# A change to a kernel

A Trainium2 kernel in Tile for eight cores. Each change is traced through the code before it is run; then its result is given, and at the end why.

## The inputs

From the reference program:

~~~python
kernel_name = 'mk_macaron_d1_jaxref_r8_922ee9'
~~~

The reference program's inputs, by name, type and shape, before any split over the cores:

~~~text
L0_attn_x: bfloat16 [8, 512, 128]
L0_attn_w1_w: bfloat16 [128, 128]
L0_attn_w1_b: bfloat16 [128]
L0_attn_v1_w: bfloat16 [128, 128]
L0_attn_v1_b: bfloat16 [128]
L0_attn_w2_w: bfloat16 [128, 128]
L0_attn_w2_b: bfloat16 [128]
L0_attn_conv_w: bfloat16 [128, 1, 3]
L0_attn_A: bfloat16 [128, 16]
L0_attn_B_ssm: bfloat16 [128, 16]
L0_attn_C_ssm: bfloat16 [128, 16]
L0_attn_D_ssm: bfloat16 [128]
L0_ffn_Wr: bfloat16 [8, 128]
L0_ffn_br: bfloat16 [8]
L0_ffn_W1: bfloat16 [8, 512, 128]
L0_ffn_b1: bfloat16 [8, 512]
L0_ffn_W2: bfloat16 [8, 128, 512]
L0_ffn_b2: bfloat16 [8, 128]
L0_ffn_ln_w: bfloat16 [128]
L0_ffn_ln_b: bfloat16 [128]
~~~

## The kernel

This version passes the check below.

~~~python
from contextlib import ExitStack
from concourse import bass, mybir
from concourse.masks import make_identity
ALL = ("core_a", "core_b", "hbm")
AF = mybir.ActivationFunctionType
OP = mybir.AluOpType
AX = mybir.AxisListType
BF = mybir.dt.bfloat16
F32 = mybir.dt.float32
R = 2
NS = 16
K = 512 // R
KA = 127
def input_shard_spec():
    return {"L0_attn_x": (ALL, None, None)}
def kernel(tc, ins, outs):
    nc = tc.nc
    V, S, G, T = nc.vector, nc.scalar, nc.gpsimd, nc.tensor
    I = {k[3:]: v for k, v in ins.items()}
    out = outs[0]
    ctx = ExitStack()
    cp = ctx.enter_context(tc.tile_pool(name="const", bufs=1))
    wp = ctx.enter_context(tc.tile_pool(name="work", bufs=2))
    hp = ctx.enter_context(tc.tile_pool(name="hbuf", bufs=4))
    ps_h = ctx.enter_context(tc.tile_pool(name="ps_h", bufs=3, space=bass.MemoryType.PSUM))
    ps_y = ctx.enter_context(tc.tile_pool(name="ps_y", bufs=2, space=bass.MemoryType.PSUM))
    ps_m = ctx.enter_context(tc.tile_pool(name="ps_m", bufs=1, space=bass.MemoryType.PSUM))
    def psm(shape, dt, tag="g"):
        return ps_m.tile(shape, dt, name="pm_" + tag, tag="pm_" + tag)
    def const(name, shape, dt=BF):
        return cp.tile(shape, dt, name=name)
    x_bf = const("x_bf", [128, 4, 128])
    w1n = const("w1n", [128, 8, 4, 128])
    w2n = const("w2n", [128, 8, 512])
    b1n = const("b1n", [8, 512])
    wrn = const("wrn", [8, 128])
    wrm = const("wrm", [8, 128])
    b2 = const("b2", [8, 128])
    lnw, lnb = const("lnw", [128, 128]), const("lnb", [128, 128])
    sw1, sv1, sw2 = (const(n, [128, 128]) for n in ("sw1", "sv1", "sw2"))
    sw1m, sv1m = const("sw1m", [128, 128]), const("sv1m", [128, 128])
    kc = const("kc", [128, 3])
    abc = const("abc", [128, 3, NS])
    dss = const("dss", [128, 1])
    w2b = const("w2b", [1, 128])
    W1, W2 = I["ffn_W1"], I["ffn_W2"]
    def ld1(q, a, b):
        q.dma_start(out=w1n[:, a:b], in_=W1[a:b].rearrange("e (p j) h -> p e (j h)", j=4))
    def ld2(q, a, b):
        q.dma_start(out=w2n[:, a:b], in_=W2[a:b].rearrange("e h f -> h e f"))
    sy, sc = nc.sync, nc.scalar
    xs = I["attn_x"][:].rearrange("b (t p) d -> p (b t) d", p=128)
    sy.dma_start(out=x_bf[:, 0, :], in_=xs[:, 0, :])
    ld1(sc, 0, 1)
    sy.dma_start(out=x_bf[:, 1:4, :], in_=xs[:, 1:4, :])
    sc.dma_start(out=b1n[:], in_=I["ffn_b1"][:])
    ld2(sy, 0, 1)
    ld1(sc, 1, 2)
    sy.dma_start(out=wrn[:], in_=I["ffn_Wr"][:])
    sc.dma_start(out=wrm[:, 127:128], in_=I["ffn_br"][:].unsqueeze(1))
    ld2(sy, 1, 2)
    ld1(sy, 2, 4)
    ld2(sy, 2, 4)
    sy.dma_start(out=b2[:], in_=I["ffn_b2"][:])
    ld1(sy, 4, 6)
    ld2(sy, 4, 6)
    ld1(sy, 6, 8)
    ld2(sy, 6, 8)
    sy.dma_start(out=lnw[:], in_=I["ffn_ln_w"][:].partition_broadcast(128))
    sy.dma_start(out=lnb[:], in_=I["ffn_ln_b"][:].partition_broadcast(128))
    for i, k in enumerate("ABC"):
        sy.dma_start(out=abc[:, i, :], in_=I["attn_A" if k == "A" else f"attn_{k}_ssm"][:])
    sy.dma_start(out=dss[:], in_=I["attn_D_ssm"][:].unsqueeze(1))
    sy.dma_start(out=kc[:], in_=I["attn_conv_w"][:].rearrange("c o k -> c (o k)"))
    sy.dma_start(out=sw1[:], in_=I["attn_w1_w"][:])
    sy.dma_start(out=sw1m[:, 127:128], in_=I["attn_w1_b"][:].unsqueeze(1))
    sy.dma_start(out=sv1[:], in_=I["attn_v1_w"][:])
    sy.dma_start(out=sv1m[:, 127:128], in_=I["attn_v1_b"][:].unsqueeze(1))
    sy.dma_start(out=sw2[:], in_=I["attn_w2_w"][:])
    sy.dma_start(out=w2b[:], in_=I["attn_w2_b"][:].unsqueeze(0))
    ident = const("ident", [128, 128])
    make_identity(nc, ident[:])
    mhalf = const("mhalf", [128, 4, 1], F32)
    G.memset(mhalf[:], -0.5)
    ones1 = const("ones1", [1, 128])
    G.memset(ones1[:], 1.0)
    warm = const("warm", [128, 512])
    G.memset(warm[:], 0.0)
    xnb = [const(f"xnb{i}", [128, 4, 128]) for i in range(3)]
    for t in xnb:
        G.memset(t[:, :, 127:128], 1.0)
    xn2T = const("xn2T", [128, 514])
    G.memset(xn2T[:, 0:1], 0.0)
    G.memset(xn2T[:, 513:514], 0.0)
    xnT = [const("xn1T", [128, 512]), xn2T[:, 1:513], const("xn3T", [128, 512])]
    res = const("res", [128, 128])
    G.memset(res[:, 127:128], -1.0)
    G.tensor_copy(out=res[:, 0:127], in_=ident[:, 0:127])
    G.affine_select(out=res[:], in_=res[:], compare_op=OP.is_ge, fill=0.0, base=126, pattern=[[0, 128]], channel_multiplier=-1)
    def fold(eng, dst, src, mid):
        shape = list(dst.shape[:-1]) + [127]
        eng.tensor_sub(out=dst[..., 0:127], in0=src[..., 0:127], in1=src[..., 127:128].to_broadcast(shape))
    w1m = const("w1m", [128, 8, 4, 128])
    w1T = const("w1T", [128, 8, 4, 128])
    w2T = const("w2T", [128, 8, 4, 128])
    wrT = const("wrT", [128, 8])
    def prep_router():
        fold(V, wrm[:], wrn[:], ())
        p = psm([128, 8], BF)
        T.transpose(p[:], wrm[:], ident[0:8, 0:8])
        V.tensor_copy(out=wrT[:], in_=p[:])
    def prep_b1():
        p = psm([128, 4, 8], BF)
        for j in range(4):
            T.transpose(p[:, j, :], b1n[:, j::4], ident[0:8, 0:8])
        V.tensor_copy(out=w1m[:, :, :, 127], in_=p[:].rearrange("p j e -> p e j"))
    def prep_expert(e):
        fold(V if e < 2 else G, w1m[:, e], w1n[:, e], ())
        p = psm([128, 8, 128], BF, "uv"[e % 2])
        for j in range(4):
            T.transpose(p[:, j, :], w1m[:, e, j, :], ident[:])
        for j in range(4):
            T.transpose(p[:, 4 + j, :], w2n[:, e, j::4], ident[:])
        S.copy(out=w1T[:, e], in_=p[:, 0:4, :])
        V.tensor_scalar_mul(out=w2T[:, e], in0=p[:, 4:8, :], scalar1=0.5)
    def stats(src, eps, nm):
        st = wp.tile([128, 6], F32, name="st_" + nm, tag="st_" + nm)
        mv = wp.tile([128, 2], F32, name="mv_" + nm, tag="mv_" + nm)
        rs = wp.tile([128, 1], F32, name="rs_" + nm, tag="rs_" + nm)
        V.bn_stats(out=st[:], in_=src)
        V.bn_aggr(out=mv[:], in_=st[:])
        V.tensor_scalar_add(out=mv[:, 1:2], in0=mv[:, 1:2], scalar1=eps)
        G.tensor_tensor(out=rs[:], in0=mv[:, 1:2], in1=mhalf[:, 0, :], op=OP.pow)
        return mv, rs
    def norm_T(src, t, k, eng):
        mv, rs = stats(src[:, t, :], 1e-5, "a")
        eng.tensor_scalar(out=xnb[k][:, t, 0:127], in0=src[:, t, 0:127], scalar1=mv[:, 0:1], scalar2=rs[:], op0=OP.subtract, op1=OP.mult)
        pt = psm([128, 128], BF)
        T.transpose(pt[:], xnb[k][:, t, :], ident[:])
        S.copy(out=xnT[k][:, t * 128:(t + 1) * 128], in_=pt[:])
    def gates(XT):
        lp = psm([128, 8], F32)
        T.matmul(lp[:], XT, wrT[:], start=True, stop=True)
        mx = wp.tile([128, 8], F32, name="mx")
        V.max(out=mx[:], in_=lp[:])
        ms = wp.tile([128, 1], F32, name="ms")
        V.tensor_add(out=ms[:], in0=mx[:, 0:1], in1=mx[:, 1:2])
        mk = wp.tile([128, 8], F32, name="mk")
        V.tensor_scalar(out=mk[:], in0=lp[:], scalar1=mx[:, 1:2], scalar2=None, op0=OP.is_ge)
        ar = wp.tile([128, 8], F32, name="ar")
        V.tensor_scalar(out=ar[:], in0=lp[:], scalar1=2.0, scalar2=ms[:], op0=OP.mult, op1=OP.subtract)
        th = wp.tile([128, 8], F32, name="th")
        S.activation(out=th[:], in_=ar[:], func=AF.Tanh, scale=0.5)
        cw = wp.tile([128, 8], F32, name="cw", bufs=4)
        V.scalar_tensor_tensor(out=cw[:], in0=th[:], scalar=1.0, in1=mk[:], op0=OP.add, op1=OP.mult)
        cwb = wp.tile([128, 8], BF, name="cwb")
        V.scalar_tensor_tensor(out=cwb[:], in0=th[:], scalar=1.0, in1=mk[:], op0=OP.add, op1=OP.mult)
        pc = psm([8, 128], BF)
        T.transpose(pc[:], cwb[:], ident[:])
        cwT = wp.tile([8, 128], BF, name="cwT")
        V.tensor_copy(out=cwT[:], in_=pc[:])
        pb = psm([128, 128], F32)
        T.matmul(pb[:], XT, res[:], start=True, stop=False)
        T.matmul(pb[:], cwT[:], b2h[:], start=False, stop=True)
        acc = wp.tile([128, 128], F32, name="acc", bufs=4)
        S.copy(out=acc[:], in_=pb[:])
        return cw, acc
    ga = {}
    def pre(src, t, k, eng):
        norm_T(src, t, k, eng)
        ga[k, t] = gates(xnT[k][:, t * 128:(t + 1) * 128])
    def ffn(src, tiles, k, dst, before=None):
        units = [(e, t) for e in range(8) for t in tiles]
        XT = {t: xnT[k][:, t * 128:(t + 1) * 128] for t in tiles}
        hT = {}
        def up(e, t):
            if before and t == tiles[0]:
                before(e)
            h = ps_h.tile([128, 4, 128], F32, name="h", tag="h")
            for j in range(4):
                T.matmul(h[:, j, :], w1T[:, e, j, :], XT[t], start=True, stop=True)
            hT[e, t] = hp.tile([128, 4, 128], BF, name="hT", tag="hT")
            S.activation(out=hT[e, t][:], in_=h[:], func=AF.Gelu)
        def down(e, t):
            cw, acc = ga[k, t]
            y = ps_y.tile([128, 128], F32, name="y", tag="y")
            for j in range(4):
                T.matmul(y[:], hT[e, t][:, j, :], w2T[:, e, j, :], start=(j == 0), stop=(j == 3))
            V.scalar_tensor_tensor(out=acc[:], in0=y[:], scalar=cw[:, e:e + 1], in1=acc[:], op0=OP.mult, op1=OP.add)
        n = len(tiles)
        for u in units[:n]:
            up(*u)
        for i, u in enumerate(units):
            if i + n < len(units):
                up(*units[i + n])
            down(*u)
        for t in tiles:
            cw, acc = ga.pop((k, t))
            mvz, rsz = stats(acc[:], 1e-12, "z")
            xb = wp.tile([128, 128], F32, name="xb")
            G.tensor_add(out=xb[:], in0=lb2[:], in1=src[:, t, :])
            V.scalar_tensor_tensor(out=acc[:], in0=acc[:], scalar=mvz[:, 0:1], in1=lw2[:], op0=OP.subtract, op1=OP.mult)
            V.scalar_tensor_tensor(out=dst(t), in0=acc[:], scalar=rsz[:], in1=xb[:], op0=OP.mult, op1=OP.add)
    wkT = const("wkT", [128, 5, 128])
    dg = const("dg", [128, 3 * NS + 2, 128])
    a2 = const("a2", [128, NS], F32)
    def prep_ssm_coef():
        co = const("co", [128, 3 * NS + 2], F32)
        pw = lambda i: co[:, i * NS:(i + 1) * NS]
        S.activation(out=pw(0), in_=abc[:, 0, :], func=AF.Tanh, scale=0.5)
        V.tensor_scalar(out=pw(0), in0=pw(0), scalar1=0.5, scalar2=0.5, op0=OP.mult, op1=OP.add)
        V.tensor_mul(out=a2[:], in0=pw(0), in1=pw(0))
        V.scalar_tensor_tensor(out=pw(2), in0=abc[:, 1, :], scalar=0.5, in1=abc[:, 2, :], op0=OP.mult, op1=OP.mult)
        V.tensor_mul(out=pw(1), in0=pw(2), in1=pw(0))
        V.tensor_reduce(out=co[:, 48:49], in_=pw(2), axis=AX.X, op=OP.add)
        V.tensor_scalar_mul(out=co[:, 49:50], in0=dss[:], scalar1=0.5)
        V.tensor_add(out=co[:, 48:49], in0=co[:, 48:49], in1=co[:, 49:50])
        for d0, d1 in [(0, 16), (48, 50), (16, 32), (32, 48)]:
            n = d1 - d0
            G.affine_select(out=dg[:, d0:d1, :], in_=co[:, d0:d1].unsqueeze(2).to_broadcast([128, n, 128]), compare_op=OP.is_equal, fill=0.0, base=0, pattern=[[0, n], [-1, 128]], channel_multiplier=1)
    def prep_ssm_w():
        fold(G, sw1m[:], sw1[:], ())
        fold(G, sv1m[:], sv1[:], ())
        kcf = const("kcf", [128, 3], F32)
        V.tensor_copy(out=kcf[:], in_=kc[:])
        p = psm([128, 5, 128], BF, "v")
        for i in range(3):
            wk = wp.tile([128, 128], BF, name="wk", tag="wk", bufs=3)
            V.tensor_scalar_mul(out=wk[:], in0=sw1m[:], scalar1=kcf[:, i:i + 1])
            T.transpose(p[:, i, :], wk[:], ident[:])
        T.transpose(p[:, 3, :], sv1m[:], ident[:])
        T.transpose(p[:, 4, :], sw2[:], ident[:])
        V.tensor_copy(out=wkT[:, 0:4, :], in_=p[:, 0:4, :])
        V.tensor_scalar_mul(out=wkT[:, 4, :], in0=p[:, 4, :], scalar1=0.5)
    DG = lambda i, s: dg[:, i * NS + s, :]
    xc = const("xc", [128, R, K])
    vg = const("vg", [128, 512])
    gt = const("gt", [128, 512])
    hs = const("hs", [128, NS, K + 1])
    G.memset(hs[:, :, 0:1], 0.0)
    def ssm(k0, k1):
        n, nk, t0, t1 = 2 * (k1 - k0), k1 - k0, 2 * k0, 2 * k1
        u = psm([128, n], F32, "u")
        for i in range(3):
            T.matmul(u[:], wkT[:, i, :], xn2T[:, t0 + i:t1 + i], start=(i == 0), stop=(i == 2))
        tu = wp.tile([128, 260], F32, name="tu")
        S.activation(out=tu[:, :n], in_=u[:], func=AF.Tanh, scale=0.5)
        V.scalar_tensor_tensor(out=xc[:, :, k0:k1].rearrange("p i k -> p k i"), in0=tu[:, :n].rearrange("p (k i) -> p k i", i=R), scalar=1.0, in1=u[:].rearrange("p (k i) -> p k i", i=R), op0=OP.add, op1=OP.mult)
        v = psm([128, n], F32, "v")
        T.matmul(v[:], wkT[:, 3, :], xn2T[:, t0 + 1:t1 + 1], start=True, stop=True)
        tv = wp.tile([128, 260], F32, name="tv")
        S.activation(out=tv[:, :n], in_=v[:], func=AF.Tanh, scale=0.5)
        V.scalar_tensor_tensor(out=vg[:, t0:t1], in0=tv[:, :n], scalar=1.0, in1=v[:], op0=OP.add, op1=OP.mult)
        gs = 512 // nk
        groups = [range(s, min(s + gs, NS)) for s in range(0, NS, gs)]
        def push(g):
            u = psm([128, gs, nk], F32, "u")
            for j, s in enumerate(g):
                T.matmul(u[:, j, :], DG(0, s), xc[:, 0, k0:k1], start=True, stop=False)
                T.matmul(u[:, j, :], ident[:], xc[:, 1, k0:k1], start=False, stop=True)
            for j, s in enumerate(g):
                V.tensor_tensor_scan(out=hs[:, s, 1 + k0:1 + k1], data0=a2[:, s:s + 1].to_broadcast([128, nk]), data1=u[:, j, :], initial=hs[:, s, k0:k0 + 1] if k0 else 0.0, op0=OP.mult, op1=OP.add)
        push(groups[0])
        yp = psm([128, R, nk], F32, "v")
        T.matmul(yp[:, 0, :], dg[:, 48, :], xc[:, 0, k0:k1], start=True, stop=False)
        T.matmul(yp[:, 1, :], dg[:, 49, :], xc[:, 1, k0:k1], start=False, stop=False)
        for i, g in enumerate(groups):
            if i + 1 < len(groups):
                push(groups[i + 1])
            for s in g:
                T.matmul(yp[:, 0, :], DG(1, s), hs[:, s, k0:k1], start=False, stop=False)
                T.matmul(yp[:, 1, :], DG(2, s), hs[:, s, 1 + k0:1 + k1], start=False, stop=(s == NS - 1))
        V.tensor_mul(out=gt[:, t0:t1].rearrange("p (k j) -> p k j", j=R), in0=yp[:].rearrange("p j k -> p k j"), in1=vg[:, t0:t1].rearrange("p (k j) -> p k j", j=R))
    def ssm_out(t):
        po = psm([128, 128], F32)
        T.matmul(po[:], gt[:, t * 128:(t + 1) * 128], wkT[:, 4, :], start=True, stop=False)
        T.matmul(po[:], ones1[:], w2b[:], start=False, stop=True)
        V.tensor_add(out=x2[:, t, :], in0=po[:], in1=x1[:, t, :])
    x1 = const("x1", [128, 4, 128], F32)
    x2 = const("x2", [128, 4, 128], F32)
    o = const("o", [128, 4, 128])
    every = [const(f"every{i}", [128, 8, 128]) for i in range(4)]
    S.preload_act_table(AF.Gelu)
    wu = psm([128, 512], F32, "v")
    for i in range(10):
        T.matmul(wu[:], warm[:, 0:128], warm[:], start=True, stop=True)
    norm_T(x_bf, 0, 0, V)
    prep_b1()
    prep_expert(0)
    norm_T(x_bf, 1, 0, V)
    prep_router()
    b2h = const("b2h", [8, 128])
    V.tensor_scalar_mul(out=b2h[:], in0=b2[:], scalar1=0.5)
    def before(e):
        if e < 7:
            prep_expert(e + 1)
        if e == 0:
            for t in range(2):
                ga[0, t] = gates(xnT[0][:, t * 128:(t + 1) * 128])
        if e == 3:
            V.tensor_scalar_mul(out=lw2[:], in0=lnw[:], scalar1=0.5)
            V.tensor_scalar_mul(out=lb2[:], in0=lnb[:], scalar1=0.5)
        if e == 4:
            pre(x_bf, 2, 0, V)
        if e == 5:
            pre(x_bf, 3, 0, V)
        if e == 6:
            prep_ssm_coef()
        if e == 7:
            prep_ssm_w()
    lw2, lb2 = const("lw2", [128, 128], F32), const("lb2", [128, 128], F32)
    X1 = lambda t: x1[:, t, :]
    ffn(x_bf, [0, 1], 0, X1, before)
    norm_T(x1, 0, 1, V)
    norm_T(x1, 1, 1, V)
    ffn(x_bf, [2], 0, X1)
    norm_T(x1, 2, 1, V)
    ffn(x_bf, [3], 0, X1)
    norm_T(x1, 3, 1, V)
    ssm(0, KA)
    ssm_out(0)
    pre(x2, 0, 2, V)
    ssm(KA, K)
    for t in range(1, 4):
        ssm_out(t)
        pre(x2, t, 2, V)
    with tc.collective(replica_groups=[list(range(8))], shared_outs=[t[:] for t in every], sems=len(every)) as cc:
        for t in range(4):
            ffn(x2, [t], 2, lambda t: o[:, t, :])
            cc.remote_dma_broadcast_einops(every[t][:], o[:, t, :], remote_sem=cc.sems[t], repeat="R p f -> S p R f")
        for t in range(4):
            cc.wait_inc(cc.sems[t], 16, acquire=[every[t][:]])
            (sy, sc)[t % 2].dma_start(out=out[:, t * 128:(t + 1) * 128, :].rearrange("r p d -> p r d"), in_=every[t][:])
    ctx.close()
~~~

## The check

Each version is built for the chip and then run in the instruction-level simulator with its race detector on. The run must end, and the outputs must be finite and agree with the reference within bounds. A version can fail by a data race, a semaphore race, a deadlock, NaN or inf, wrong values, a read of memory that it has not written, or a refusal by the build. The simulator fills memory that was never written with NaN and refuses most reads of bytes that still belong to an earlier tile. Tile gives a tile its slot at its first write; tiles of one tag take their slots in the order in which the code first writes them, while other ready work may be reordered; a deadlock over slots is found when the kernel is built.

## Change 1, to the kernel above

~~~diff
--- before.py
+++ after.py
@@ -7,22 +7,24 @@
 AX = mybir.AxisListType
 BF = mybir.dt.bfloat16
 F32 = mybir.dt.float32
-R = 2
 NS = 16
-K = 512 // R
-KA = 127
+PIECES = [(0, 254, 2), (254, 382, 1), (382, 512, 1)]
+DEPTH = 3
 def input_shard_spec():
     return {"L0_attn_x": (ALL, None, None)}
 def kernel(tc, ins, outs):
+    with tc.manual_schedule():
+        body(tc, ins, outs)
+def body(tc, ins, outs):
     nc = tc.nc
     V, S, G, T = nc.vector, nc.scalar, nc.gpsimd, nc.tensor
     I = {k[3:]: v for k, v in ins.items()}
     out = outs[0]
     ctx = ExitStack()
     cp = ctx.enter_context(tc.tile_pool(name="const", bufs=1))
-    wp = ctx.enter_context(tc.tile_pool(name="work", bufs=2))
-    hp = ctx.enter_context(tc.tile_pool(name="hbuf", bufs=4))
-    ps_h = ctx.enter_context(tc.tile_pool(name="ps_h", bufs=3, space=bass.MemoryType.PSUM))
+    wp = ctx.enter_context(tc.tile_pool(name="work", bufs=3))
+    hp = ctx.enter_context(tc.tile_pool(name="hbuf", bufs=DEPTH + 2))
+    ps_h = ctx.enter_context(tc.tile_pool(name="ps_h", bufs=DEPTH, space=bass.MemoryType.PSUM))
     ps_y = ctx.enter_context(tc.tile_pool(name="ps_y", bufs=2, space=bass.MemoryType.PSUM))
     ps_m = ctx.enter_context(tc.tile_pool(name="ps_m", bufs=1, space=bass.MemoryType.PSUM))
     def psm(shape, dt, tag="g"):
@@ -78,26 +80,28 @@
     sy.dma_start(out=sv1m[:, 127:128], in_=I["attn_v1_b"][:].unsqueeze(1))
     sy.dma_start(out=sw2[:], in_=I["attn_w2_w"][:])
     sy.dma_start(out=w2b[:], in_=I["attn_w2_b"][:].unsqueeze(0))
-    ident = const("ident", [128, 128])
-    make_identity(nc, ident[:])
-    mhalf = const("mhalf", [128, 4, 1], F32)
+    warm = const("warm", [128, 512])
+    V.memset(warm[:], 0.0)
+    mhalf = const("mhalf", [128, 1], F32)
     G.memset(mhalf[:], -0.5)
-    ones1 = const("ones1", [1, 128])
-    G.memset(ones1[:], 1.0)
-    warm = const("warm", [128, 512])
-    G.memset(warm[:], 0.0)
     xnb = [const(f"xnb{i}", [128, 4, 128]) for i in range(3)]
     for t in xnb:
         G.memset(t[:, :, 127:128], 1.0)
+    ident = const("ident", [128, 128])
+    make_identity(nc, ident[:])
     xn2T = const("xn2T", [128, 514])
-    G.memset(xn2T[:, 0:1], 0.0)
-    G.memset(xn2T[:, 513:514], 0.0)
     xnT = [const("xn1T", [128, 512]), xn2T[:, 1:513], const("xn3T", [128, 512])]
     res = const("res", [128, 128])
     G.memset(res[:, 127:128], -1.0)
     G.tensor_copy(out=res[:, 0:127], in_=ident[:, 0:127])
     G.affine_select(out=res[:], in_=res[:], compare_op=OP.is_ge, fill=0.0, base=126, pattern=[[0, 128]], channel_multiplier=-1)
-    def fold(eng, dst, src, mid):
+    ones1 = const("ones1", [1, 128])
+    def late_constants():
+        G.memset(ones1[:], 1.0)
+        G.memset(xn2T[:, 0:1], 0.0)
+        G.memset(xn2T[:, 513:514], 0.0)
+        G.memset(hs[0][:, :, 0:1], 0.0)
+    def fold(eng, dst, src):
         shape = list(dst.shape[:-1]) + [127]
         eng.tensor_sub(out=dst[..., 0:127], in0=src[..., 0:127], in1=src[..., 127:128].to_broadcast(shape))
     w1m = const("w1m", [128, 8, 4, 128])
@@ -105,7 +109,7 @@
     w2T = const("w2T", [128, 8, 4, 128])
     wrT = const("wrT", [128, 8])
     def prep_router():
-        fold(V, wrm[:], wrn[:], ())
+        fold(V, wrm[:], wrn[:])
         p = psm([128, 8], BF)
         T.transpose(p[:], wrm[:], ident[0:8, 0:8])
         V.tensor_copy(out=wrT[:], in_=p[:])
@@ -114,8 +118,9 @@
         for j in range(4):
             T.transpose(p[:, j, :], b1n[:, j::4], ident[0:8, 0:8])
         V.tensor_copy(out=w1m[:, :, :, 127], in_=p[:].rearrange("p j e -> p e j"))
+    def fold_expert(e):
+        fold(V if e < 2 else G, w1m[:, e], w1n[:, e])
     def prep_expert(e):
-        fold(V if e < 2 else G, w1m[:, e], w1n[:, e], ())
         p = psm([128, 8, 128], BF, "uv"[e % 2])
         for j in range(4):
             T.transpose(p[:, j, :], w1m[:, e, j, :], ident[:])
@@ -130,205 +135,278 @@
         V.bn_stats(out=st[:], in_=src)
         V.bn_aggr(out=mv[:], in_=st[:])
         V.tensor_scalar_add(out=mv[:, 1:2], in0=mv[:, 1:2], scalar1=eps)
-        G.tensor_tensor(out=rs[:], in0=mv[:, 1:2], in1=mhalf[:, 0, :], op=OP.pow)
+        G.tensor_tensor(out=rs[:], in0=mv[:, 1:2], in1=mhalf[:], op=OP.pow)
         return mv, rs
-    def norm_T(src, t, k, eng):
+    def norm(src, t, k):
         mv, rs = stats(src[:, t, :], 1e-5, "a")
-        eng.tensor_scalar(out=xnb[k][:, t, 0:127], in0=src[:, t, 0:127], scalar1=mv[:, 0:1], scalar2=rs[:], op0=OP.subtract, op1=OP.mult)
+        yield
+        V.tensor_scalar(out=xnb[k][:, t, 0:127], in0=src[:, t, 0:127], scalar1=mv[:, 0:1], scalar2=rs[:], op0=OP.subtract, op1=OP.mult)
         pt = psm([128, 128], BF)
         T.transpose(pt[:], xnb[k][:, t, :], ident[:])
+        yield
         S.copy(out=xnT[k][:, t * 128:(t + 1) * 128], in_=pt[:])
-    def gates(XT):
+        yield
+    ga = {}
+    def gates(t, k):
+        XT = xnT[k][:, t * 128:(t + 1) * 128]
         lp = psm([128, 8], F32)
         T.matmul(lp[:], XT, wrT[:], start=True, stop=True)
         mx = wp.tile([128, 8], F32, name="mx")
         V.max(out=mx[:], in_=lp[:])
         ms = wp.tile([128, 1], F32, name="ms")
         V.tensor_add(out=ms[:], in0=mx[:, 0:1], in1=mx[:, 1:2])
+        ar = wp.tile([128, 8], F32, name="ar")
+        V.tensor_scalar(out=ar[:], in0=lp[:], scalar1=2.0, scalar2=ms[:], op0=OP.mult, op1=OP.subtract)
         mk = wp.tile([128, 8], F32, name="mk")
         V.tensor_scalar(out=mk[:], in0=lp[:], scalar1=mx[:, 1:2], scalar2=None, op0=OP.is_ge)
-        ar = wp.tile([128, 8], F32, name="ar")
-        V.tensor_scalar(out=ar[:], in0=lp[:], scalar1=2.0, scalar2=ms[:], op0=OP.mult, op1=OP.subtract)
         th = wp.tile([128, 8], F32, name="th")
         S.activation(out=th[:], in_=ar[:], func=AF.Tanh, scale=0.5)
-        cw = wp.tile([128, 8], F32, name="cw", bufs=4)
-        V.scalar_tensor_tensor(out=cw[:], in0=th[:], scalar=1.0, in1=mk[:], op0=OP.add, op1=OP.mult)
+        yield
         cwb = wp.tile([128, 8], BF, name="cwb")
         V.scalar_tensor_tensor(out=cwb[:], in0=th[:], scalar=1.0, in1=mk[:], op0=OP.add, op1=OP.mult)
+        cw = wp.tile([128, 8], F32, name="cw", bufs=5)
+        V.scalar_tensor_tensor(out=cw[:], in0=th[:], scalar=1.0, in1=mk[:], op0=OP.add, op1=OP.mult)
         pc = psm([8, 128], BF)
         T.transpose(pc[:], cwb[:], ident[:])
+        yield
         cwT = wp.tile([8, 128], BF, name="cwT")
         V.tensor_copy(out=cwT[:], in_=pc[:])
         pb = psm([128, 128], F32)
         T.matmul(pb[:], XT, res[:], start=True, stop=False)
         T.matmul(pb[:], cwT[:], b2h[:], start=False, stop=True)
-        acc = wp.tile([128, 128], F32, name="acc", bufs=4)
+        yield
+        acc = wp.tile([128, 128], F32, name="acc", bufs=5)
         S.copy(out=acc[:], in_=pb[:])
-        return cw, acc
-    ga = {}
-    def pre(src, t, k, eng):
-        norm_T(src, t, k, eng)
-        ga[k, t] = gates(xnT[k][:, t * 128:(t + 1) * 128])
-    def ffn(src, tiles, k, dst, before=None):
-        units = [(e, t) for e in range(8) for t in tiles]
-        XT = {t: xnT[k][:, t * 128:(t + 1) * 128] for t in tiles}
-        hT = {}
-        def up(e, t):
-            if before and t == tiles[0]:
-                before(e)
-            h = ps_h.tile([128, 4, 128], F32, name="h", tag="h")
-            for j in range(4):
-                T.matmul(h[:, j, :], w1T[:, e, j, :], XT[t], start=True, stop=True)
-            hT[e, t] = hp.tile([128, 4, 128], BF, name="hT", tag="hT")
-            S.activation(out=hT[e, t][:], in_=h[:], func=AF.Gelu)
-        def down(e, t):
-            cw, acc = ga[k, t]
-            y = ps_y.tile([128, 128], F32, name="y", tag="y")
-            for j in range(4):
-                T.matmul(y[:], hT[e, t][:, j, :], w2T[:, e, j, :], start=(j == 0), stop=(j == 3))
-            V.scalar_tensor_tensor(out=acc[:], in0=y[:], scalar=cw[:, e:e + 1], in1=acc[:], op0=OP.mult, op1=OP.add)
-        n = len(tiles)
-        for u in units[:n]:
-            up(*u)
-        for i, u in enumerate(units):
-            if i + n < len(units):
-                up(*units[i + n])
-            down(*u)
-        for t in tiles:
-            cw, acc = ga.pop((k, t))
-            mvz, rsz = stats(acc[:], 1e-12, "z")
-            xb = wp.tile([128, 128], F32, name="xb")
-            G.tensor_add(out=xb[:], in0=lb2[:], in1=src[:, t, :])
-            V.scalar_tensor_tensor(out=acc[:], in0=acc[:], scalar=mvz[:, 0:1], in1=lw2[:], op0=OP.subtract, op1=OP.mult)
-            V.scalar_tensor_tensor(out=dst(t), in0=acc[:], scalar=rsz[:], in1=xb[:], op0=OP.mult, op1=OP.add)
+        ga[k, t] = cw, acc
+        yield
+    def pre(src, t, k):
+        yield from norm(src, t, k)
+        yield from gates(t, k)
+    def post(src, t, k, dst):
+        cw, acc = ga.pop((k, t))
+        mv, rs = stats(acc[:], 1e-12, "z")
+        xb = wp.tile([128, 128], F32, name="xb")
+        G.tensor_add(out=xb[:], in0=lb2[:], in1=src[:, t, :])
+        V.scalar_tensor_tensor(out=acc[:], in0=acc[:], scalar=mv[:, 0:1], in1=lw2[:], op0=OP.subtract, op1=OP.mult)
+        yield
+        V.scalar_tensor_tensor(out=dst, in0=acc[:], scalar=rs[:], in1=xb[:], op0=OP.mult, op1=OP.add)
+        yield
+    hT = {}
+    def up(k, e, t):
+        h = ps_h.tile([128, 4, 128], F32, name="h", tag="h")
+        for j in range(4):
+            T.matmul(h[:, j, :], w1T[:, e, j, :], xnT[k][:, t * 128:(t + 1) * 128], start=True, stop=True)
+        hT[k, e, t] = hp.tile([128, 4, 128], BF, name="hT", tag="hT")
+        S.activation(out=hT[k, e, t][:], in_=h[:], func=AF.Gelu)
+    def down(k, e, t):
+        cw, acc = ga[k, t]
+        y = ps_y.tile([128, 128], F32, name="y", tag="y")
+        hh = hT.pop((k, e, t))
+        for j in range(4):
+            T.matmul(y[:], hh[:, j, :], w2T[:, e, j, :], start=(j == 0), stop=(j == 3))
+        V.scalar_tensor_tensor(out=acc[:], in0=y[:], scalar=cw[:, e:e + 1], in1=acc[:], op0=OP.mult, op1=OP.add)
     wkT = const("wkT", [128, 5, 128])
     dg = const("dg", [128, 3 * NS + 2, 128])
-    a2 = const("a2", [128, NS], F32)
-    def prep_ssm_coef():
-        co = const("co", [128, 3 * NS + 2], F32)
+    aa = const("aa", [128, 2, NS], F32)
+    co = const("co", [128, 3 * NS + 2], F32)
+    def diags(d0, d1):
+        n = d1 - d0
+        G.affine_select(out=dg[:, d0:d1, :], in_=co[:, d0:d1].unsqueeze(2).to_broadcast([128, n, 128]), compare_op=OP.is_equal, fill=0.0, base=0, pattern=[[0, n], [-1, 128]], channel_multiplier=1)
+    def prep_ssm():
         pw = lambda i: co[:, i * NS:(i + 1) * NS]
         S.activation(out=pw(0), in_=abc[:, 0, :], func=AF.Tanh, scale=0.5)
+        kcf = const("kcf", [128, 3], F32)
+        V.tensor_copy(out=kcf[:], in_=kc[:])
+        V.scalar_tensor_tensor(out=pw(2), in0=abc[:, 1, :], scalar=0.5, in1=abc[:, 2, :], op0=OP.mult, op1=OP.mult)
+        V.tensor_scalar_mul(out=co[:, 49:50], in0=dss[:], scalar1=0.5)
+        yield
         V.tensor_scalar(out=pw(0), in0=pw(0), scalar1=0.5, scalar2=0.5, op0=OP.mult, op1=OP.add)
-        V.tensor_mul(out=a2[:], in0=pw(0), in1=pw(0))
-        V.scalar_tensor_tensor(out=pw(2), in0=abc[:, 1, :], scalar=0.5, in1=abc[:, 2, :], op0=OP.mult, op1=OP.mult)
+        V.tensor_copy(out=aa[:, 0, :], in_=pw(0))
+        V.tensor_mul(out=aa[:, 1, :], in0=pw(0), in1=pw(0))
         V.tensor_mul(out=pw(1), in0=pw(2), in1=pw(0))
         V.tensor_reduce(out=co[:, 48:49], in_=pw(2), axis=AX.X, op=OP.add)
-        V.tensor_scalar_mul(out=co[:, 49:50], in0=dss[:], scalar1=0.5)
         V.tensor_add(out=co[:, 48:49], in0=co[:, 48:49], in1=co[:, 49:50])
-        for d0, d1 in [(0, 16), (48, 50), (16, 32), (32, 48)]:
-            n = d1 - d0
-            G.affine_select(out=dg[:, d0:d1, :], in_=co[:, d0:d1].unsqueeze(2).to_broadcast([128, n, 128]), compare_op=OP.is_equal, fill=0.0, base=0, pattern=[[0, n], [-1, 128]], channel_multiplier=1)
-    def prep_ssm_w():
-        fold(G, sw1m[:], sw1[:], ())
-        fold(G, sv1m[:], sv1[:], ())
-        kcf = const("kcf", [128, 3], F32)
-        V.tensor_copy(out=kcf[:], in_=kc[:])
-        p = psm([128, 5, 128], BF, "v")
+        late_constants()
+        fold(G, sw1m[:], sw1[:])
+        fold(G, sv1m[:], sv1[:])
+        diags(0, 16)
+        yield
+        wk = wp.tile([128, 3, 128], BF, name="wk", tag="wk", bufs=1)
         for i in range(3):
-            wk = wp.tile([128, 128], BF, name="wk", tag="wk", bufs=3)
-            V.tensor_scalar_mul(out=wk[:], in0=sw1m[:], scalar1=kcf[:, i:i + 1])
-            T.transpose(p[:, i, :], wk[:], ident[:])
+            V.tensor_scalar_mul(out=wk[:, i, :], in0=sw1m[:], scalar1=kcf[:, i:i + 1])
+        diags(48, 50)
+        diags(16, 32)
+        yield
+        p = psm([128, 5, 128], BF)
+        for i in range(3):
+            T.transpose(p[:, i, :], wk[:, i, :], ident[:])
         T.transpose(p[:, 3, :], sv1m[:], ident[:])
         T.transpose(p[:, 4, :], sw2[:], ident[:])
+        diags(32, 48)
+        yield
         V.tensor_copy(out=wkT[:, 0:4, :], in_=p[:, 0:4, :])
         V.tensor_scalar_mul(out=wkT[:, 4, :], in0=p[:, 4, :], scalar1=0.5)
+        yield
     DG = lambda i, s: dg[:, i * NS + s, :]
-    xc = const("xc", [128, R, K])
+    xc = [const(f"xc{i}", [128, r, (b - a) // r]) for i, (a, b, r) in enumerate(PIECES)]
+    hs = [const(f"hs{i}", [128, NS, (b - a) // r + 1]) for i, (a, b, r) in enumerate(PIECES)]
     vg = const("vg", [128, 512])
     gt = const("gt", [128, 512])
-    hs = const("hs", [128, NS, K + 1])
-    G.memset(hs[:, :, 0:1], 0.0)
-    def ssm(k0, k1):
-        n, nk, t0, t1 = 2 * (k1 - k0), k1 - k0, 2 * k0, 2 * k1
+    def ssm(i):
+        t0, t1, r = PIECES[i]
+        n = t1 - t0
+        nk = n // r
+        H, X = hs[i], xc[i]
         u = psm([128, n], F32, "u")
-        for i in range(3):
-            T.matmul(u[:], wkT[:, i, :], xn2T[:, t0 + i:t1 + i], start=(i == 0), stop=(i == 2))
-        tu = wp.tile([128, 260], F32, name="tu")
+        for j in range(3):
+            T.matmul(u[:], wkT[:, j, :], xn2T[:, t0 + j:t1 + j], start=(j == 0), stop=(j == 2))
+        tu = wp.tile([128, 256], F32, name="tu", bufs=2)
         S.activation(out=tu[:, :n], in_=u[:], func=AF.Tanh, scale=0.5)
-        V.scalar_tensor_tensor(out=xc[:, :, k0:k1].rearrange("p i k -> p k i"), in0=tu[:, :n].rearrange("p (k i) -> p k i", i=R), scalar=1.0, in1=u[:].rearrange("p (k i) -> p k i", i=R), op0=OP.add, op1=OP.mult)
         v = psm([128, n], F32, "v")
         T.matmul(v[:], wkT[:, 3, :], xn2T[:, t0 + 1:t1 + 1], start=True, stop=True)
-        tv = wp.tile([128, 260], F32, name="tv")
+        tv = wp.tile([128, 256], F32, name="tv", bufs=2)
         S.activation(out=tv[:, :n], in_=v[:], func=AF.Tanh, scale=0.5)
+        yield
+        V.scalar_tensor_tensor(out=X[:].rearrange("p i k -> p k i"), in0=tu[:, :n].rearrange("p (k i) -> p k i", i=r), scalar=1.0, in1=u[:].rearrange("p (k i) -> p k i", i=r), op0=OP.add, op1=OP.mult)
         V.scalar_tensor_tensor(out=vg[:, t0:t1], in0=tv[:, :n], scalar=1.0, in1=v[:], op0=OP.add, op1=OP.mult)
-        gs = 512 // nk
-        groups = [range(s, min(s + gs, NS)) for s in range(0, NS, gs)]
-        def push(g):
-            u = psm([128, gs, nk], F32, "u")
-            for j, s in enumerate(g):
-                T.matmul(u[:, j, :], DG(0, s), xc[:, 0, k0:k1], start=True, stop=False)
-                T.matmul(u[:, j, :], ident[:], xc[:, 1, k0:k1], start=False, stop=True)
-            for j, s in enumerate(g):
-                V.tensor_tensor_scan(out=hs[:, s, 1 + k0:1 + k1], data0=a2[:, s:s + 1].to_broadcast([128, nk]), data1=u[:, j, :], initial=hs[:, s, k0:k0 + 1] if k0 else 0.0, op0=OP.mult, op1=OP.add)
-        push(groups[0])
-        yp = psm([128, R, nk], F32, "v")
-        T.matmul(yp[:, 0, :], dg[:, 48, :], xc[:, 0, k0:k1], start=True, stop=False)
-        T.matmul(yp[:, 1, :], dg[:, 49, :], xc[:, 1, k0:k1], start=False, stop=False)
-        for i, g in enumerate(groups):
-            if i + 1 < len(groups):
-                push(groups[i + 1])
-            for s in g:
-                T.matmul(yp[:, 0, :], DG(1, s), hs[:, s, k0:k1], start=False, stop=False)
-                T.matmul(yp[:, 1, :], DG(2, s), hs[:, s, 1 + k0:1 + k1], start=False, stop=(s == NS - 1))
-        V.tensor_mul(out=gt[:, t0:t1].rearrange("p (k j) -> p k j", j=R), in0=yp[:].rearrange("p j k -> p k j"), in1=vg[:, t0:t1].rearrange("p (k j) -> p k j", j=R))
+        if i:
+            V.tensor_copy(out=H[:, :, 0:1], in_=hs[i - 1][:, :, -1:])
+        yield
+        yp = psm([128, r, nk], F32, "v")
+        if r == 2:
+            T.matmul(yp[:, 0, :], dg[:, 48, :], X[:, 0, :], start=True, stop=False)
+        T.matmul(yp[:, r - 1, :], dg[:, 49, :], X[:, r - 1, :], start=(r == 1), stop=False)
+        for s0 in range(0, NS, 4):
+            if r == 2:
+                w = psm([128, 4, nk], F32, "u")
+                for s in range(4):
+                    T.matmul(w[:, s, :], DG(0, s0 + s), X[:, 0, :], start=True, stop=False)
+                    T.matmul(w[:, s, :], ident[:], X[:, 1, :], start=False, stop=True)
+            for s in range(s0, s0 + 4):
+                V.tensor_tensor_scan(out=H[:, s, 1:], data0=aa[:, r - 1, s:s + 1].to_broadcast([128, nk]), data1=w[:, s - s0, :] if r == 2 else X[:, 0, :], initial=H[:, s, 0:1] if i else 0.0, op0=OP.mult, op1=OP.add)
+                if s % 2:
+                    yield
+            for s in range(s0, s0 + 4):
+                if r == 2:
+                    T.matmul(yp[:, 0, :], DG(1, s), H[:, s, 0:nk], start=False, stop=False)
+                T.matmul(yp[:, r - 1, :], DG(2, s), H[:, s, 1:], start=False, stop=(s == NS - 1))
+        yield
+        V.tensor_mul(out=gt[:, t0:t1].rearrange("p (k j) -> p k j", j=r), in0=yp[:].rearrange("p j k -> p k j"), in1=vg[:, t0:t1].rearrange("p (k j) -> p k j", j=r))
+        yield
     def ssm_out(t):
         po = psm([128, 128], F32)
         T.matmul(po[:], gt[:, t * 128:(t + 1) * 128], wkT[:, 4, :], start=True, stop=False)
         T.matmul(po[:], ones1[:], w2b[:], start=False, stop=True)
+        yield
         V.tensor_add(out=x2[:, t, :], in0=po[:], in1=x1[:, t, :])
+        yield from pre(x2, t, 2)
     x1 = const("x1", [128, 4, 128], F32)
     x2 = const("x2", [128, 4, 128], F32)
     o = const("o", [128, 4, 128])
     every = [const(f"every{i}", [128, 8, 128]) for i in range(4)]
+    lw2, lb2 = const("lw2", [128, 128], F32), const("lb2", [128, 128], F32)
+    b2h = const("b2h", [8, 128])
+    chains = []
+    def start(g):
+        chains.append(g)
+        return g
+    def pump(n=1):
+        for _ in range(n):
+            for g in list(chains):
+                if next(g, chains) is chains:
+                    chains.remove(g)
+    def finish(g):
+        while g in chains:
+            pump()
+    def seq(*gs):
+        for g in gs:
+            yield from g
+    def after(g):
+        while g in chains:
+            yield
+    def both(*gs):
+        gs = list(gs)
+        while gs:
+            for g in list(gs):
+                if next(g, gs) is gs:
+                    gs.remove(g)
+            if gs:
+                yield
+    wu = psm([128, 512], F32, "v")
+    for i in range(8):
+        T.matmul(wu[:], warm[:, 0:128], warm[:], start=True, stop=True)
     S.preload_act_table(AF.Gelu)
-    wu = psm([128, 512], F32, "v")
-    for i in range(10):
-        T.matmul(wu[:], warm[:, 0:128], warm[:], start=True, stop=True)
-    norm_T(x_bf, 0, 0, V)
+    n0, n1 = norm(x_bf, 0, 0), norm(x_bf, 1, 0)
+    next(n0)
+    fold_expert(0)
+    next(n1)
     prep_b1()
+    next(n0)
+    next(n0)
     prep_expert(0)
-    norm_T(x_bf, 1, 0, V)
+    next(n1)
+    next(n1)
+    fold_expert(1)
+    fold_expert(2)
+    up(0, 0, 0)
+    up(0, 0, 1)
     prep_router()
-    b2h = const("b2h", [8, 128])
     V.tensor_scalar_mul(out=b2h[:], in0=b2[:], scalar1=0.5)
-    def before(e):
-        if e < 7:
-            prep_expert(e + 1)
-        if e == 0:
-            for t in range(2):
-                ga[0, t] = gates(xnT[0][:, t * 128:(t + 1) * 128])
-        if e == 3:
-            V.tensor_scalar_mul(out=lw2[:], in0=lnw[:], scalar1=0.5)
-            V.tensor_scalar_mul(out=lb2[:], in0=lnb[:], scalar1=0.5)
-        if e == 4:
-            pre(x_bf, 2, 0, V)
-        if e == 5:
-            pre(x_bf, 3, 0, V)
-        if e == 6:
-            prep_ssm_coef()
-        if e == 7:
-            prep_ssm_w()
-    lw2, lb2 = const("lw2", [128, 128], F32), const("lb2", [128, 128], F32)
+    prep_expert(1)
+    fold_expert(3)
+    g = both(gates(0, 0), gates(1, 0))
+    for _ in g:
+        pass
+    ahead = [(0, 0, 0), (0, 0, 1)]
+    def scales():
+        V.tensor_scalar_mul(out=lw2[:], in0=lnw[:], scalar1=0.5)
+        V.tensor_scalar_mul(out=lb2[:], in0=lnb[:], scalar1=0.5)
+    stream = [(0, e, t) for e in range(8) for t in (0, 1)] + [(0, e, t) for t in (2, 3) for e in range(8)] + [(2, e, t) for t in range(4) for e in range(8)]
+    issued = 2
+    wait_for = {}
+    A = None
+    cc = ctx.enter_context(tc.collective(replica_groups=[list(range(8))], shared_outs=[t[:] for t in every], sems=len(every)))
+    def send(t):
+        cc.remote_dma_broadcast_einops(every[t][:], o[:, t, :], remote_sem=cc.sems[t], repeat="R p f -> S p R f")
+        yield
+    def store(t):
+        cc.wait_inc(cc.sems[t], 16, acquire=[every[t][:]])
+        sy.dma_start(out=out[:, t * 128:(t + 1) * 128, :].rearrange("r p d -> p r d"), in_=every[t][:])
     X1 = lambda t: x1[:, t, :]
-    ffn(x_bf, [0, 1], 0, X1, before)
-    norm_T(x1, 0, 1, V)
-    norm_T(x1, 1, 1, V)
-    ffn(x_bf, [2], 0, X1)
-    norm_T(x1, 2, 1, V)
-    ffn(x_bf, [3], 0, X1)
-    norm_T(x1, 3, 1, V)
-    ssm(0, KA)
-    ssm_out(0)
-    pre(x2, 0, 2, V)
-    ssm(KA, K)
-    for t in range(1, 4):
-        ssm_out(t)
-        pre(x2, t, 2, V)
-    with tc.collective(replica_groups=[list(range(8))], shared_outs=[t[:] for t in every], sems=len(every)) as cc:
-        for t in range(4):
-            ffn(x2, [t], 2, lambda t: o[:, t, :])
-            cc.remote_dma_broadcast_einops(every[t][:], o[:, t, :], remote_sem=cc.sems[t], repeat="R p f -> S p R f")
-        for t in range(4):
-            cc.wait_inc(cc.sems[t], 16, acquire=[every[t][:]])
-            (sy, sc)[t % 2].dma_start(out=out[:, t * 128:(t + 1) * 128, :].rearrange("r p d -> p r d"), in_=every[t][:])
+    for i, (k, e, t) in enumerate(stream):
+        while issued < len(stream) and issued <= i + DEPTH:
+            kk, ee, tt = stream[issued]
+            if kk == 0 and tt == 0 and ee < 7:
+                prep_expert(ee + 1)
+                if ee + 3 < 8:
+                    fold_expert(ee + 3)
+            if (kk, tt) in wait_for:
+                finish(wait_for.pop((kk, tt)))
+            up(kk, ee, tt)
+            issued += 1
+        down(k, e, t)
+        if k == 0 and t == 1:
+            if e == 2:
+                wait_for[0, 2] = start(pre(x_bf, 2, 0))
+            if e == 4:
+                wait_for[0, 3] = start(pre(x_bf, 3, 0))
+                scales()
+            if e == 4:
+                start(prep_ssm())
+            if e == 7:
+                A = start(seq(both(seq(post(x_bf, 0, 0, X1(0)), norm(x1, 0, 1)), seq(post(x_bf, 1, 0, X1(1)), norm(x1, 1, 1))), ssm(0), ssm_out(0)))
+                wait_for[2, 0] = A
+        elif k == 0 and t == 2 and e == 7:
+            A = wait_for[2, 1] = start(seq(post(x_bf, 2, 0, X1(2)), norm(x1, 2, 1), after(A), ssm(1), ssm_out(1)))
+        elif k == 0 and t == 3 and e == 7:
+            B = start(seq(post(x_bf, 3, 0, X1(3)), norm(x1, 3, 1), after(A), ssm(2), both(ssm_out(2), ssm_out(3))))
+            wait_for[2, 2] = wait_for[2, 3] = B
+        elif k == 2 and e == 7:
+            start(seq(post(x2, t, 2, o[:, t, :]), send(t)))
+        if k == 2 and e == 6 and t:
+            store(t - 1)
+        pump()
+    while chains:
+        pump()
+    store(3)
     ctx.close()
~~~

### Trace

**Step 1. The diff in order, no judgement.**
- Constants: `PIECES` of 254, 128 and 130 columns replace `R`, `K`, `KA`; `DEPTH = 3`.
- `kernel` runs `body` under `tc.manual_schedule()`.
- Pools: work bufs 3, hbuf 5, `ps_h` 3; `ps_y` 2; `ps_m` 1 slot per tag `pm_g`, `pm_u`, `pm_v`.
- Constants are reordered; `late_constants` takes the memsets of `ones1`, the `xn2T` edges and `hs[0]`.
- `fold_expert` is split from `prep_expert`.
- `norm`, `gates`, `pre`, `post`, `prep_ssm`, `ssm`, `ssm_out` become generators with yields, often between a PSUM write and its read.
- `up`/`down` are keyed (k, e, t); `cw` and `acc` have 5 bufs.
- `xc`, `hs` are per piece; the two single-step pieces scan `X` directly.
- `chains`, `pump`, `finish`, `seq`, `after`, `both`; one stream of 64 units drives everything.
- The collective is entered early; stores are interleaved and all on sync.

**Step 2. Space and banks.** `ps_h` tiles are 4*128*4 = 2048 B, one bank, three slots: 3 banks. `ps_y` takes 2, `ps_m` 3. The total is 8 of 8, so it fits. Largest `pm_u`: 4*127*4 = 2032 B. `pm_v` with r=2: 2*127*4 = 1016 B. All fit a bank.

**Step 3. Start-up writers.** `warm` is memset before its matmul. `xnb` column 127 is set before `norm`. `w1m[...,127]` is written by `prep_b1` before `prep_expert(0)`, and `fold_expert(0)` writes 0:127. `fold_expert(1)` and `fold_expert(2)` precede `prep_expert(1)`; in the stream, `prep_expert(ee + 1)` at ee=1 uses fold 2, and at ee=2 uses fold 3, already called. Every fold precedes its use. `b2h` is written before `gates`. No unwritten read here.

**Step 4. Start-up use of `pm_g`.** Does `both(gates(0, 0), gates(1, 0))` block on the single slot? Round 2 writes pc0, then pc1, which waits for the `cwT` copy of pc0 in round 3. The V queue is cwb0, cw0, cwb1, cw1, cwT0, cwT1; cwT0 needs only pc0. Round 3 writes pb0, which waits for cwT1, and cwT1 needs pc1, which stands ahead of pb0 on T. pb1 waits for acc0's copy on S, with nothing on S ahead of it that needs later T work. With per-engine program order this finishes.

**Step 5. What makes a cycle.** A second `pm_g` write on T waits for the reader of the first. If that reader is on S or V and is traced after an `up` whose matmuls stand behind the blocked write on T, the queues can close a ring. The Trainium skill gives ScalarE as strict FIFO and says MATMULs start and complete in program order, only LDWEIGHTS being pulled ahead. So the pump turns must be counted.

**Step 6. Turns of `pre`.** Each `next` runs:
1. stats;
2. normalise, `T.transpose(pt[:], ...)` into `pm_g`;
3. `S.copy` of pt;
4. `lp`, its V reads, tanh;
5. cwb, cw, pc;
6. cwT copy, then the two matmuls into `pb`, yield;
7. `S.copy(out=acc[:], in_=pb[:])`;
8. end.

In the first 16 units, i = 2e + t. `if e == 2` with t=1 is i=5, and `pump()` runs at the end of the same trip, so pre(2) takes turn n at i = 4+n: turn 5 at i=9, turn 6 at i=10, turn 7 at i=11. `if e == 4` is i=9, where pre(3) and `prep_ssm` are appended: pre(3) has turn 1 at i=9 and turn 2 at i=10.

**Step 7. Pump at i=10.** `chains` is [pre2, pre3, prep_ssm]. pre2's turn 6 copies pc to `cwT`, writes `pb` (`pm_g`) and yields with `pb` unread. pre3's turn 2 then issues its V normalise and `T.transpose(pt[:], ...)`, also `pm_g`. With one slot, that transpose must wait for the read of `pb`, which is `S.copy(out=acc[:], in_=pb[:])`, not traced until the pump at i=11.

**Step 8. Trip i=11 up to that copy.** On entry `issued` is 14 (i=10 issued index 13), and 14 <= 11+3, so `up(0, 7, 0)` is traced; ee=7 gives no prep, and `wait_for` has no (0, 0). It puts four h matmuls on T, behind pre3's transpose, and `S.activation(... func=AF.Gelu)` on S. `down` for unit 11 follows, then the pump, whose first act is pre2's `S.copy` of `pb`. The queues are:
- T: pb matmuls, pre3 transpose (needs the acc copy), h matmuls of (0,7,0).
- S: Gelu of (0,7,0) (needs those h matmuls), acc copy of pb.

The transpose waits for the acc copy; the copy stands behind the Gelu; the Gelu waits for matmuls behind the transpose. That is a closed ring.

**Step 9. Does anything open it?** Could the `h` slots matter? No: a free slot still leaves the matmuls behind the transpose. Could the copy move ahead of the Gelu? The automatic scheduler could do so, but the whole body is under `manual_schedule`, whose name and the hand-placed yields indicate order as written. Its definition is not printed. Could pre2 have been finished earlier? `finish(wait_for.pop((0, 2)))` comes when index 16 is issued, at i=13, after the ring.

**Step 10. Remaining places, briefly.** `prep_ssm` writes `p` in `pm_g` at i=12 and reads it at i=13; pre3's pc write at i=13 waits for V copies in the same pump, with no `up` between, so that one closes. `hs[i][:, :, 0:1]` for later pieces is copied from the previous piece, and `after(A)` orders the tracing. Piece 0 ends at 254, and its conv reads `xn2T` up to column 255, token 254, from tiles 0 and 1: written. For r=1, `yp` uses coefficient 49 (D) and `DG(2)` with start first: the recurrence is consistent. `store` traces each wait after its send: `post` and `send` run within three pumps, and the store follows at e=6 of the next tile, or for tile 3 after `while chains: pump()` has ended.

**Step 11. Weighing.** No value, space or unwritten-read fault was found. The ring over the single `pm_g` slot at i=10 and 11 is certain if order is kept as written, and it would be met while the kernel is built. The doubt is only whether the unseen manual mode keeps that order. The forecast is a deadlock.

Verdict before the run: it deadlocks (chance of passing: 15 in 100).

### Result

The version deadlocked.

~~~text
concourse.bass_interp.DeadlockException: Deadlock detected!
Tile pm_g_615 (needed by I-616, InstMatmult from kernel.py::145) is waiting for a slot of tag 'pm_g' (without tag= or offset=, a tile's tag is its name) of pool 'ps_m' (bufs=1); all of that tag's slots are held by pm_g_611.
If the tiles on a line above must be live at the same time, raise bufs= for their tag or give some of them another tag.
Core 0, ins I-631, InstMatmult from kernel.py::198 deadlocked waiting for instruction I-616, InstMatmult from kernel.py::145 to start in instruction I-631
Core 0, ins I-632, InstMatmult from kernel.py::198 deadlocked waiting for instruction I-631, InstMatmult from kernel.py::198 to start in instruction I-632
Core 0, ins I-633, InstMatmult from kernel.py::198 deadlocked waiting for instruction I-632, InstMatmult from kernel.py::198 to start in instruction I-633
Core 0, ins I-636, InstActivation from kernel.py::200 deadlocked waiting for instruction I-632, InstMatmult from kernel.py::198 to complete in instruction I-636
Core 0, ins I-636, InstActivation from kernel.py::200 deadlocked waiting for instruction I-634, InstMatmult from kernel.py::198 to complete in instruction I-636
Core 0, ins I-636, InstActivation from kernel.py::200 deadlocked waiting for instruction I-631, InstMatmult from concourse/ker
~~~

## Trying a fix

Steps 7 and 8 found this ring. pm_g_611 is pre2's `pb`; pm_g_615 with I-616 (line 145) is pre3's transpose; I-631 and I-632 (line 198) are matmuls of unit (0, 7, 0), I-636 (line 200) its Gelu. A repair can trace each `pm_g` tile's last read before the next tile's first write.

~~~diff
--- before.py
+++ after.py
@@ -138,16 +138,24 @@
         G.tensor_tensor(out=rs[:], in0=mv[:, 1:2], in1=mhalf[:], op=OP.pow)
         return mv, rs
+    pg = []
+    def hold():
+        while pg:
+            yield
+        pg.append(1)
     def norm(src, t, k):
         mv, rs = stats(src[:, t, :], 1e-5, "a")
         yield
         V.tensor_scalar(out=xnb[k][:, t, 0:127], in0=src[:, t, 0:127], scalar1=mv[:, 0:1], scalar2=rs[:], op0=OP.subtract, op1=OP.mult)
+        yield from hold()
         pt = psm([128, 128], BF)
         T.transpose(pt[:], xnb[k][:, t, :], ident[:])
         yield
         S.copy(out=xnT[k][:, t * 128:(t + 1) * 128], in_=pt[:])
+        pg.clear()
         yield
     ga = {}
     def gates(t, k):
         XT = xnT[k][:, t * 128:(t + 1) * 128]
+        yield from hold()
         lp = psm([128, 8], F32)
         T.matmul(lp[:], XT, wrT[:], start=True, stop=True)
@@ -160,4 +168,5 @@
         mk = wp.tile([128, 8], F32, name="mk")
         V.tensor_scalar(out=mk[:], in0=lp[:], scalar1=mx[:, 1:2], scalar2=None, op0=OP.is_ge)
+        pg.clear()
         th = wp.tile([128, 8], F32, name="th")
         S.activation(out=th[:], in_=ar[:], func=AF.Tanh, scale=0.5)
@@ -167,4 +176,5 @@
         cw = wp.tile([128, 8], F32, name="cw", bufs=5)
         V.scalar_tensor_tensor(out=cw[:], in0=th[:], scalar=1.0, in1=mk[:], op0=OP.add, op1=OP.mult)
+        yield from hold()
         pc = psm([8, 128], BF)
         T.transpose(pc[:], cwb[:], ident[:])
@@ -178,4 +188,5 @@
         acc = wp.tile([128, 128], F32, name="acc", bufs=5)
         S.copy(out=acc[:], in_=pb[:])
+        pg.clear()
         ga[k, t] = cw, acc
         yield
@@ -238,4 +249,5 @@
         diags(16, 32)
         yield
+        yield from hold()
         p = psm([128, 5, 128], BF)
         for i in range(3):
@@ -247,4 +259,5 @@
         V.tensor_copy(out=wkT[:, 0:4, :], in_=p[:, 0:4, :])
         V.tensor_scalar_mul(out=wkT[:, 4, :], in0=p[:, 4, :], scalar1=0.5)
+        pg.clear()
         yield
     DG = lambda i, s: dg[:, i * NS + s, :]
@@ -295,4 +308,5 @@
         yield
     def ssm_out(t):
+        yield from hold()
         po = psm([128, 128], F32)
         T.matmul(po[:], gt[:, t * 128:(t + 1) * 128], wkT[:, 4, :], start=True, stop=False)
@@ -300,4 +314,5 @@
         yield
         V.tensor_add(out=x2[:, t, :], in0=po[:], in1=x1[:, t, :])
+        pg.clear()
         yield from pre(x2, t, 2)
     x1 = const("x1", [128, 4, 128], F32)
~~~

A chain now yields until `pg` is empty, so a `pm_g` write waits only for reads already traced. Holders never wait on another chain, and start-up `next` counts stay the same. The risk is a shifted turn: `prep_ssm` reads `p` at i=13, before `ssm(0)`, and pre3 copies `acc` at i=17, before `finish` at i=21. The work tags keep enough slots. The early collective, unreached so far, is the main doubt. Chance of passing: 84 in 100.

The patched version passed the check.

The pass confirms that the ring is gone; the patched version was not run on a chip. The patch cures the fault for the check. It gives up tracing one chain's `pm_g` write before the reads of another chain's tile, and one hold spans `pc` and `pb`. That is stricter than a repair must be: Step 4 shows `pc1` written before the copy of `pc0` is traced, with no ring, because nothing ahead of that copy on V needs work behind the blocked write. The run tested the holds together, so those in `prep_ssm` and `ssm_out` are not proven alone.

## Why change 1 failed

The rule is that under a manual schedule a write to a one-slot tag must not wait for a reader traced later, when an instruction ahead of that reader on its queue needs work that stands behind the write. It comes from the message (one slot, held) and from tracing order. The original kernel also had `bufs=1`, but traced each `pm_g` write and its readers with no other chain between.

On a chip. The build stops while the instructions are being ordered, so no program exists and nothing reaches a chip.

The trace in hindsight. The forecast of change 1 was right. Steps 6 to 8 decided it.

Step 2 is false in "Largest `pm_u`: 4*127*4 = 2032 B": `prep_expert` puts `[128, 8, 128]` BF in `pm_u` for even experts, which is 2048 B, still one bank.

Step 10 left out the paired chains started at i=15: at i=18 both norms would write `pt` in one pump, with the copies traced only after the next `up`. That is the same ring in the failing version, which no run reached; `hold()` in `norm` removes it in the patched version.

Step 9 rested on the unprinted `manual_schedule`; the result settles that the blocking order stood.

To carry over. When straight-line code under a manual schedule is cut into interleaved generators, check for each yield between a write to a one-slot tag and its reader which other chain may write that tag, and which instructions land on the reader's queue before it.
